# Softmax exponentials of the later routing half moved from the Scalar engine to a GpSimd power operation

A Trainium2 kernel in raw Bass, reviewed for correctness before it was run.

## The reference

~~~python
import numpy as np
import jax
import jax.numpy as jnp
def _softmax(x, axis=-1):
    return jax.nn.softmax(x, axis=axis)
def _gelu(x):
    return jax.nn.gelu(x, approximate=True)
def _silu(x):
    return jax.nn.silu(x)
def _sigmoid(x):
    return jax.nn.sigmoid(x)
def _layernorm(x, axis=-1, eps=1e-05):
    m = jnp.mean(x, axis=axis, keepdims=True)
    v = jnp.var(x, axis=axis, keepdims=True)
    return (x - m) / jnp.sqrt(v + eps)
def _scatter_add(tgt, idx, src, axis=0):
    return tgt.at[idx].add(src)
def _segment_sum(src, seg, n):
    return jax.ops.segment_sum(src, seg, n)
kernel_name = 'mk_seq_postln_d1_jaxref_r8_546702'
def setup_inputs(seed: int=0):
    np.random.seed(seed)
    _w = jnp.asarray
    def _L0_attn_setup():
        import jax, jax.numpy as jnp
        import numpy as np
        B, T, E, H, W = (2, 256, 128, 16, 128)
        D = E // H
        SCALE = 1.0 / float(np.sqrt(D))
        def _sliding_window_mask(t, window):
            i = jnp.arange(t)[:, None]
            j = jnp.arange(t)[None, :]
            return (j <= i) & (j >= i - window + 1)
        key = jax.random.key(seed)
        k1, k2, k3 = jax.random.split(key, 3)
        x = jax.random.normal(k1, (B, T, E), dtype=jnp.float32)
        w_qkv = jax.random.normal(k2, (3 * E, E), dtype=jnp.float32) * 0.02
        w_out = jax.random.normal(k3, (E, E), dtype=jnp.float32) * 0.02
        return {'x': x, 'w_qkv': w_qkv, 'w_out': w_out}
    _L0_attn_in = _L0_attn_setup()
    def _L0_ffn_setup():
        import jax, jax.numpy as jnp
        import numpy as np
        D, H, E, K = (128, 128, 8, 2)
        def _moe(x, router_w, w_in, b_in, w_out, b_out):
            B, S, Dm = x.shape
            T = B * S
            x2 = x.reshape(T, Dm)
            logits = x2 @ router_w
            probs = jax.nn.softmax(logits, axis=-1)
            top_p, top_e = jax.lax.top_k(probs, K)
            flat_e = top_e.reshape(-1)
            flat_p = top_p.reshape(-1)
            tok = jnp.repeat(jnp.arange(T), K)
            order = jnp.argsort(flat_e)
            se, sp, st = (flat_e[order], flat_p[order], tok[order])
            xd = x2[st]
            N = xd.shape[0]
            h = jnp.zeros((N, H), x.dtype)
            for e in range(E):
                m = (se == e)[:, None]
                h = h + jnp.where(m, jax.nn.gelu(xd @ w_in[e] + b_in[e]), 0.0)
            y = jnp.zeros((N, Dm), x.dtype)
            for e in range(E):
                m = (se == e)[:, None]
                y = y + jnp.where(m, h @ w_out[e] + b_out[e], 0.0)
            y = y * sp[:, None]
            out = jnp.zeros((T, Dm), x.dtype).at[st].add(y)
            return out.reshape(B, S, Dm)
        key = jax.random.key(seed)
        ks = jax.random.split(key, 5)
        s = lambda k, shape, scale: jax.random.normal(k, shape, dtype=jnp.float32) * scale
        return {'input_batch': s(ks[0], (2, 64, D), 1.0), 'router_w': s(ks[1], (D, E), D ** (-0.5)), 'w_in': s(ks[2], (E, D, H), D ** (-0.5)), 'b_in': jnp.zeros((E, H), jnp.float32), 'w_out': s(ks[3], (E, H, D), H ** (-0.5)), 'b_out': jnp.zeros((E, D), jnp.float32)}
    _L0_ffn_in = _L0_ffn_setup()
    _d = {'L0_attn_x': _L0_attn_in['x'], 'L0_attn_w_qkv': _L0_attn_in['w_qkv'], 'L0_attn_w_out': _L0_attn_in['w_out'], 'L0_ffn_router_w': _L0_ffn_in['router_w'], 'L0_ffn_w_in': _L0_ffn_in['w_in'], 'L0_ffn_b_in': _L0_ffn_in['b_in'], 'L0_ffn_w_out': _L0_ffn_in['w_out'], 'L0_ffn_b_out': _L0_ffn_in['b_out']}
    _x0 = _d['L0_attn_x']
    _d['L0_attn_x'] = jax.random.normal(jax.random.fold_in(jax.random.key(seed), 1), (8, 256, 128), dtype=_x0.dtype)
    del _x0
    return _d
def reference(L0_attn_x, L0_attn_w_qkv, L0_attn_w_out, L0_ffn_router_w, L0_ffn_w_in, L0_ffn_b_in, L0_ffn_w_out, L0_ffn_b_out):
    def _L0_attn_ref(x, w_qkv, w_out):
        import jax, jax.numpy as jnp
        import numpy as np
        B, T, E, H, W = (2, 256, 128, 16, 128)
        D = E // H
        SCALE = 1.0 / float(np.sqrt(D))
        def _sliding_window_mask(t, window):
            i = jnp.arange(t)[:, None]
            j = jnp.arange(t)[None, :]
            return (j <= i) & (j >= i - window + 1)
        b, t, e = x.shape
        qkv = x @ w_qkv.T
        q, k, v = jnp.split(qkv, 3, axis=-1)
        def to_heads(a):
            return a.reshape(b, t, H, D).transpose(0, 2, 1, 3)
        q, k, v = (to_heads(q), to_heads(k), to_heads(v))
        att = jnp.einsum('bhqd,bhkd->bhqk', q, k) * jnp.float32(SCALE)
        allowed = _sliding_window_mask(t, W)
        att = jnp.where(allowed[None, None], att, jnp.float32(-jnp.inf))
        att = jax.nn.softmax(att, axis=-1)
        out = jnp.einsum('bhqk,bhkd->bhqd', att, v)
        out = out.transpose(0, 2, 1, 3).reshape(b, t, e)
        return out @ w_out.T
    def _L0_ffn_ref(input_batch, router_w, w_in, b_in, w_out, b_out):
        import jax, jax.numpy as jnp
        import numpy as np
        D, H, E, K = (128, 128, 8, 2)
        def _moe(x, router_w, w_in, b_in, w_out, b_out):
            B, S, Dm = x.shape
            T = B * S
            x2 = x.reshape(T, Dm)
            logits = x2 @ router_w
            probs = jax.nn.softmax(logits, axis=-1)
            top_p, top_e = jax.lax.top_k(probs, K)
            flat_e = top_e.reshape(-1)
            flat_p = top_p.reshape(-1)
            tok = jnp.repeat(jnp.arange(T), K)
            order = jnp.argsort(flat_e)
            se, sp, st = (flat_e[order], flat_p[order], tok[order])
            xd = x2[st]
            N = xd.shape[0]
            h = jnp.zeros((N, H), x.dtype)
            for e in range(E):
                m = (se == e)[:, None]
                h = h + jnp.where(m, jax.nn.gelu(xd @ w_in[e] + b_in[e]), 0.0)
            y = jnp.zeros((N, Dm), x.dtype)
            for e in range(E):
                m = (se == e)[:, None]
                y = y + jnp.where(m, h @ w_out[e] + b_out[e], 0.0)
            y = y * sp[:, None]
            out = jnp.zeros((T, Dm), x.dtype).at[st].add(y)
            return out.reshape(B, S, Dm)
        return _moe(input_batch, router_w, w_in, b_in, w_out, b_out)
    x = L0_attn_x
    x = _layernorm(x + _L0_attn_ref(x, L0_attn_w_qkv, L0_attn_w_out), axis=-1)
    x = _layernorm(x + _L0_ffn_ref(x, L0_ffn_router_w, L0_ffn_w_in, L0_ffn_b_in, L0_ffn_w_out, L0_ffn_b_out), axis=-1)
    return x
_drawn_inputs = setup_inputs
def setup_inputs(seed=0):
    import zlib
    import numpy as np
    out = dict(_drawn_inputs(seed))
    spreads = {'L0_ffn_b_in': (0.0, 0.28), 'L0_ffn_b_out': (0.0, 0.1)}
    factors = {'L0_attn_w_qkv': 4.406, 'L0_attn_w_out': 3.755}
    for name, (base, spread) in spreads.items():
        noise = np.random.default_rng([zlib.crc32(name.encode()), seed]).standard_normal(out[name].shape)
        drawn = base * np.exp(spread * noise) if base else spread * noise
        out[name] = jnp.asarray(drawn.astype(out[name].dtype))
    for name, factor in factors.items():
        out[name] = (out[name] * factor).astype(out[name].dtype)
    return out
~~~

## The kernel before

This version passed the check below.

Parts that the change does not touch are left out, as marked.

~~~python
import concourse.bass as bass
from concourse import mybir
from contextlib import ExitStack
F32 = mybir.dt.float32
F32R = mybir.dt.float32r
BF16 = mybir.dt.bfloat16
ALU = mybir.AluOpType
ACT = mybir.ActivationFunctionType
X_AXIS = mybir.AxisListType.X
P = 128
B = 8
T = 256
E = 128
H = 16
D = E // H
NX = 8
PARTS = 3
PRODUCTS = ((0, 1), (0, 0), (0, 2), (1, 0), (1, 1), (2, 0))
ROWS = len(PRODUCTS) * D
KROWS = ROWS + PARTS
GB = 32
PAIRS = H // 2
QUADS = H // 4
TILES = B * T // P
CH = 512
CT = CH // P
NCH = B * T // CH
VW = 32
SCALE = 1.0 / float(D) ** 0.5
EPS = 1e-5
LOAD_WARM_UP = 8
WARM_UP = 30
MASKED = -(2.0 ** 100)
TWO_BF16_ONES = 1.0019378662109375
STACKS = 4
TURN_MAX, VALUES, S2, PV = 8, 12, 11, 15
COPY_O, TURN_O, TURN_ATTN, PROJECT_OUT, TURN_X1, LOGITS = 22, 23, 25, 26, 30, 31
PROJECT_QK = -14
LAST_S1, LAST_S2 = 8 * B - 1, 8 * B - 1 + S2
SCORE_JOBS = {0: (False, 0), 1: (True, 0), 2: (True, 2), 4: (False, 4), 5: (True, 4), 6: (True, 6)}
JOBS = 2 * len(SCORE_JOBS)
def batch_at(slot, offset):
    b, r = divmod(slot - offset, 8)
    return b if r == 0 and 0 <= b < B else None
def pair_at(slot):
    n = slot - S2
    return divmod(n, PAIRS) if 0 <= n < B * PAIRS else None
def quad_at(slot):
    n, r = divmod(slot - PV, 2)
    return divmod(n, QUADS) if r == 0 and 0 <= n < B * QUADS else None
def jobs_at(slot):
    b, r = divmod(slot, 8)
    if b >= B or r not in SCORE_JOBS:
        return None
    second, pair = SCORE_JOBS[r]
    return b, second, pair, b * JOBS + 2 * list(SCORE_JOBS).index(r)
def attention_moe(nc, x_t, x, wqkv_t, wout_t, router_w, w_in, b_in_t, w_out, b_out, out):
    scratch = nc.dram_tensor("scratch", [2, 2, ROWS, 2, PAIRS * T], BF16, kind="Internal").ap()
    with ExitStack() as ctx:
        def sb(name, shape, dt=F32):
            return ctx.enter_context(nc.sbuf_tensor(name, shape, dt))
        def sem(name):
            return ctx.enter_context(nc.semaphore(name))
        score_bank = [ctx.enter_context(nc.psum_tensor(f"score_bank{i}", [P, 512], F32)) for i in range(3)]
        st = ctx.enter_context(nc.psum_tensor("st", [P, 2, 512], F32))
        o_bank = ctx.enter_context(nc.psum_tensor("o_bank", [P, 512], F32))
        misc = [ctx.enter_context(nc.psum_tensor(f"misc{i}", [P, 512], F32)) for i in range(2)]
        hid_bank = [score_bank[0][:, :], score_bank[1][:, :]]
        y_bank = [score_bank[2][:, :], st[:, 0, :], st[:, 1, :], o_bank[:, :]]
        gate_bank, bias_bank = misc
        ident = sb("ident", [P, P])
        ident_bf = sb("ident_bf", [P, P], BF16)
        minus_bf = sb("minus_bf", [P, P], BF16)
        edges = sb("edges", [P, 3, 64], BF16)
        idle_rows = sb("idle_rows", [P, CH], BF16)
        half_power = sb("half_power", [P, CT])
        wqkv_sb = sb("wqkv_sb", [P, 3 * E])
        wout_sb = sb("wout_sb", [P, E])
        router_sb = sb("router_sb", [P, NX])
        b_in_sb = sb("b_in_sb", [P, NX])
        b_out_rows = sb("b_out_rows", [PARTS * GB, E])
        b_out_rest = sb("b_out_rest", [PARTS * GB, E])
        b_out_part = sb("b_out_part", [PARTS * GB, E], BF16)
        b_out_stack = sb("b_out_stack", [PARTS * GB, E], BF16)
        w_in_sb = sb("w_in_sb", [P, NX, P])
        w_in_hi = sb("w_in_hi", [P, NX, P], F32R)
        w_in_lo = sb("w_in_lo", [P, NX, P], F32R)
        w_out_sb = sb("w_out_sb", [P, NX, E])
        x_t_sb = sb("x_t_sb", [P, B * T])
        x_sb = sb("x_rows", [P, TILES, E])
        parts = [sb(f"parts{i}", [P, PARTS, 2, T], BF16) for i in range(2)]
        qs = [sb(f"qs{i}", [P, PAIRS, T], BF16) for i in range(STACKS)]
        ks = [sb(f"ks{i}", [P, PAIRS, T], BF16) for i in range(STACKS)]
        v_sb = [sb(f"v{i}", [P, 2, H, VW]) for i in range(2)]
        max_parts = [sb(f"max_parts{i}", [P, 2, 2, PARTS, PAIRS]) for i in range(2)]
        max_t = sb("max_t", [2 * PARTS * PAIRS, T], BF16)
        probs = [sb(f"probs{g}", [P, 3, 4, P]) for g in range(QUADS)]
        o_t = sb("o_t", [P, 2, T])
        inv_sum = sb("inv_sum", [P, 2, H])
        attn = sb("attn", [P, 2, E])
        attn_t = sb("attn_t", [P, T])
        resid = sb("resid", [P, 2, E])
        stats = sb("stats", [P, 2, 6])
        moments = sb("moments", [P, 2, 2])
        var_eps = sb("var_eps", [P, 2])
        rstd = sb("rstd", [P, 2])
        x1 = sb("x1_rows", [P, TILES, E])
        x1_t = sb("x1_t", [P, T])
        x1_hi = sb("x1_hi", [P, B * T], F32R)
        x1_lo = sb("x1_lo", [P, B * T], F32R)
        logits = sb("logits", [P, TILES, NX])
        route = [sb(f"route{i}", [P, TILES, NX]) for i in range(6)]
        row_stat = [sb(f"row_stat{i}", [P, TILES]) for i in range(6)]
        rank_w = sb("rank_w", [P, TILES, NX])
        gate = sb("gate", [P, TILES, NX])
        gate_rest = sb("gate_rest", [P, CT, NX])
        gate_parts = sb("gate_parts", [P, CT, PARTS, GB], BF16)
        gate_t = sb("gate_t", [PARTS * GB, CH], BF16)
        hid = [sb(f"hid{i}", [P, CH]) for i in range(2)]
        stats2 = sb("stats2", [P, CT, 6])
        moments2 = sb("moments2", [P, CT, 2])
        var2 = sb("var2", [P, CT])
        rstd2 = sb("rstd2", [P, CT])
        shift2 = sb("shift2", [P, CT])
        y_sb = sb("y_sb", [P, CT, E])
        qkv_w_loaded, out_w_loaded, moe_w_loaded = sem("qkv_w_loaded"), sem("out_w_loaded"), sem("moe_w_loaded")
        x_t_loaded = [sem(f"x_t_loaded{i}") for i in range(4)]
        x_loaded = sem("x_loaded")
        base_ready, consts_ready, half_ready = sem("base_ready"), sem("consts_ready"), sem("half_ready")
        idle_zeroed, ones_ready = sem("idle_zeroed"), sem("ones_ready")
        v_zeroed, v_ones = sem("v_zeroed"), sem("v_ones")
        qk_projected, v_projected = sem("qk_projected"), sem("v_projected")
        part_top, part_rest, part_mid, part_low = sem("part_top"), sem("part_rest"), sem("part_mid"), sem("part_low")
        scratch_written = [sem(f"scratch_written{i}") for i in range(2)]
        stacked = [sem(f"stacked{i}") for i in range(STACKS)]
        max_stacked = [sem(f"max_stacked{i}") for i in range(STACKS)]
        v_padded = sem("v_padded")
        scores_ready, maxima = sem("scores_ready"), sem("maxima")
        max_rested, max_split = sem("max_rested"), sem("max_split")
        max_turned, max_copied = sem("max_turned"), sem("max_copied")
        st_ready, exp_done, masked, pv_done = sem("st_ready"), sem("exp_done"), sem("masked"), sem("pv_done")
        o_copied, o_turned, sums_inverted, normed = sem("o_copied"), sem("o_turned"), sem("sums_inverted"), sem("normed")
        attn_turned, attn_copied, projected = sem("attn_turned"), sem("attn_copied"), sem("projected")
        resid_done, stats_done, moments_done = sem("resid_done"), sem("stats_done"), sem("moments_done")
        eps_added, rstd_done, x1_done = sem("eps_added"), sem("rstd_done"), sem("x1_done")
        x1_turned, x1_copied, x1_hi_done, x1_lo_done = sem("x1_turned"), sem("x1_copied"), sem("x1_hi_done"), sem("x1_lo_done")
        logits_ready, logits_copied = sem("logits_ready"), sem("logits_copied")
        w_hi_done, w_lo_done = sem("w_hi_done"), sem("w_lo_done")
        routing, route_shifted, route_exp, gate_done = sem("routing"), sem("route_shifted"), sem("route_exp"), sem("gate_done")
        rank_ready = sem("rank_ready")
        b_out_loaded = sem("b_out_loaded")
        b_out_zeroed, b_out_steps, gate_pad, gate_split = sem("b_out_zeroed"), sem("b_out_steps"), sem("gate_pad"), sem("gate_split")
        gate_turned, gate_copied, bias_ready = sem("gate_turned"), sem("gate_copied"), sem("bias_ready")
        hid_ready, gelu_done, y_ready, y_added = sem("hid_ready"), sem("gelu_done"), sem("y_ready"), sem("y_added")
        bias_added, stats2_done, moments2_done = sem("bias_added"), sem("stats2_done"), sem("moments2_done")
# ... lines 156 to 159 left out
        EARLY, LATE = slice(0, TILES // 2), slice(TILES // 2, TILES)
# ... lines 161 to 170 left out
                sp.dma_start(bass.AP(scratch.tensor, at, [[T, P], [step * E * T, len(places)], [1, T]]),
                             parts[b % 2][:, part, operand, :].unsqueeze(1).to_broadcast([P, len(places), T])).then_inc(scratch_written[b % 2], 16)
            def write_parts(b):
                if b >= 2:
                    sp.wait_ge(stacked[(b - 2) % STACKS], 64 * ((b - 2) // STACKS + 1))
                sp.wait_ge(part_top, b + 1)
                copies(b, 0, 0)
                copies(b, 1, 0)
                sp.wait_ge(part_mid, b + 1)
                copies(b, 0, 1)
                copies(b, 1, 1)
                sp.wait_ge(part_low, b + 1)
                q_at, k_at = PRODUCTS.index((2, 0)), len(PRODUCTS) + PRODUCTS.index((0, 2))
                at = scratch.offset + (b % 2 * 2 * len(PRODUCTS) + q_at) * E * T
                sp.dma_start(bass.AP(scratch.tensor, at, [[T, P], [(k_at - q_at) * E * T, 2], [1, T]]),
                             parts[b % 2][:, 2, :, :]).then_inc(scratch_written[b % 2], 16)
            def stack(b):
                sp.wait_ge(scratch_written[b % 2], 80 * (b // 2 + 1))
                if b >= STACKS:
                    sp.wait_ge(st_ready, PAIRS * (b - STACKS + 1))
                for i, operand in enumerate((qs, ks)):
                    for r in range(2):
                        sp.dma_start(operand[b % STACKS][64 * r:64 * r + ROWS, :, :],
                                     scratch[b % 2, i, :, r, :].rearrange("a (n t) -> a n t", n=PAIRS)).then_inc(stacked[b % STACKS], 16)
            def stack_max(b):
                sp.wait_ge(max_copied, b + 1)
                for r in range(2):
                    sp.dma_start(qs[b % STACKS][64 * r + ROWS:64 * r + KROWS, :, :],
                                 max_t[r * PARTS * PAIRS:(r + 1) * PARTS * PAIRS, :]).then_inc(max_stacked[b % STACKS], 16)
            sp.dma_start(wqkv_sb[:, :], wqkv_t).then_inc(qkv_w_loaded, 16)
            sp.dma_start(x_t_sb[:, 0:T], x_t[:, 0:T]).then_inc(x_t_loaded[0], 16)
            sp.dma_start(x_t_sb[:, T:2 * T], x_t[:, T:2 * T]).then_inc(x_t_loaded[1], 16)
            sp.dma_start(x_t_sb[:, 2 * T:4 * T], x_t[:, 2 * T:4 * T]).then_inc(x_t_loaded[2], 16)
            sp.wait_ge(b_out_zeroed, 1)
            for i in range(PARTS):
                sp.dma_start(b_out_rows[i * GB:i * GB + PARTS * NX, :],
                             bass.AP(b_out.tensor, b_out.offset, [[0, PARTS], [E, NX], [1, E]])).then_inc(b_out_loaded, 16)
            write_parts(0)
            sp.wait_ge(ones_ready, 1)
            stack(0)
            write_parts(1)
            sp.wait_ge(ones_ready, 2)
            stack(1)
            sp.dma_start(x_t_sb[:, 4 * T:B * T], x_t[:, 4 * T:B * T]).then_inc(x_t_loaded[3], 16)
            sp.dma_start(wout_sb[:, :], wout_t).then_inc(out_w_loaded, 16)
            sp.dma_start(router_sb[:, :], router_w).then_inc(moe_w_loaded, 16)
            sp.dma_start(b_in_sb[:, :], b_in_t).then_inc(moe_w_loaded, 16)
            sp.dma_start(x_sb[:, :, :], x.rearrange("(n p) e -> p n e", p=P)).then_inc(x_loaded, 16)
            sp.wait_ge(ones_ready, STACKS)
            for slot in range(LAST_S1 + 2):
                b = batch_at(slot, TURN_MAX)
                if b is not None:
                    stack_max(b)
                b = batch_at(slot, PROJECT_QK + 2)
                if b is not None:
                    write_parts(b)
                b = batch_at(slot, PROJECT_QK + 3)
                if b is not None:
                    stack(b)
                if slot == 3:
                    sp.dma_start(w_in_sb[:, :, :], w_in.rearrange("e d h -> d e h")).then_inc(moe_w_loaded, 16)
                    sp.dma_start(w_out_sb[:, :, :], w_out.rearrange("e h d -> h e d")).then_inc(moe_w_loaded, 16)
            for c in range(NCH):
                for half in range(2):
                    sp.wait_ge(y_normed, c * CT + 2 * half + 2)
                    at = c * CH + half * (CH // 2)
                    sp.dma_start(out[at:at + CH // 2, :].rearrange("(n p) e -> p n e", p=P),
                                 y_sb[:, 2 * half:2 * half + 2, :]).then_inc(stored[half], 16)
            for half in range(2):
                sp.wait_ge(stored[half], NCH * 16)
        @block.gpsimd
        def _(pool):
            pool.memset(b_out_rows[:, :], 0.0).then_inc(b_out_zeroed, 1)
            for m in (ident, ident_bf, minus_bf):
                pool.memset(m[:, :], 0.0).then_inc(base_ready, 1)
            pool.memset(edges[:, 0:2, :], 0.0).then_inc(base_ready, 1)
            pool.memset(edges[:, 2, :], MASKED).then_inc(base_ready, 1)
            pool.memset(half_power[:, :], -0.5).then_inc(half_ready, 1)
            pool.wait_ge(base_ready, 5)
            for m, one in ((minus_bf, -1.0), (ident_bf, 1.0)):
                pool.affine_select(out=m[:, :], in_=m[:, :], compare_op=ALU.not_equal, fill=one, base=0,
                                   pattern=[[-1, P]], channel_multiplier=1).then_inc(consts_ready, 1)
            for lo in (0, 64):
                pool.wait_ge(consts_ready, 2 + lo // 32)
                before, after = edges[lo:lo + 64, 0, :], edges[lo:lo + 64, 1, :]
                pool.affine_select(out=before, in_=before, compare_op=ALU.is_gt, fill=MASKED, base=0,
                                   pattern=[[1, 64]], channel_multiplier=-1).then_inc(consts_ready, 1)
                pool.affine_select(out=after, in_=after, compare_op=ALU.is_ge, fill=MASKED, base=0,
                                   pattern=[[-1, 64]], channel_multiplier=1).then_inc(consts_ready, 1)
            pool.wait_ge(consts_ready, 6)
            pool.affine_select(out=ident[:, :], in_=ident[:, :], compare_op=ALU.not_equal, fill=1.0, base=0,
                               pattern=[[-1, P]], channel_multiplier=1).then_inc(consts_ready, 1)
            for par in range(2):
                pool.memset(v_sb[par][:, :, :, :], 0.0).then_inc(v_zeroed, 1)
            pool.wait_ge(v_zeroed, 2)
            for par in range(2):
                for kt in range(2):
                    for s in range(2):
                        ones = v_sb[par][:, kt, :, :].rearrange("p (t s j) c -> p t s j c", t=2, s=2)[:, :, s, :, (D + 1) * s + D]
                        pool.memset(ones, 1.0).then_inc(v_ones, 1)
            for e in range(NX):
                pool.memset(rank_w[:, :, e:e + 1], float(NX - e)).then_inc(rank_ready, 1)
            pool.memset(gate_parts[:, :, :, :], 0.0).then_inc(gate_pad, 1)
            def stack_b_out():
                pool.wait_ge(b_out_loaded, 16 * PARTS)
                pool.tensor_copy(b_out_part[:, :], b_out_rows[:, :]).then_inc(b_out_steps, 1)
                pool.wait_ge(b_out_steps, 1)
                pool.tensor_tensor(b_out_rest[:, :], b_out_rows[:, :], b_out_part[:, :], ALU.subtract).then_inc(b_out_steps, 1)
                pool.tensor_copy(b_out_stack[0:GB, :], b_out_rows[0:GB, :]).then_inc(b_out_steps, 1)
                pool.wait_ge(b_out_steps, 3)
                pool.tensor_copy(b_out_part[:, :], b_out_rest[:, :]).then_inc(b_out_steps, 1)
                pool.wait_ge(b_out_steps, 4)
                pool.tensor_copy(b_out_stack[GB:2 * GB, :], b_out_rest[GB:2 * GB, :]).then_inc(b_out_steps, 1)
                pool.wait_ge(b_out_steps, 5)
                pool.tensor_tensor(b_out_stack[2 * GB:3 * GB, :], b_out_rest[2 * GB:3 * GB, :], b_out_part[2 * GB:3 * GB, :],
                                   ALU.subtract).then_inc(b_out_steps, 1)
                pool.wait_ge(b_out_steps, 6)
            def split_gates(c):
                def block(a):
                    return gate_parts[:, :, :, a * NX:(a + 1) * NX]
                def thrice(ap):
                    return ap.unsqueeze(2).to_broadcast([P, CT, PARTS, NX])
                own = gate[:, c * CT:(c + 1) * CT, :]
                pool.wait_ge(gate_done, 1 + c // 2)
                if c:
                    pool.wait_ge(gate_turned, c)
                pool.tensor_copy(block(0), thrice(own)).then_inc(gate_split, 1)
                pool.wait_ge(gate_split, c * 4 + 1)
                pool.tensor_tensor(gate_rest[:, :, :], own, gate_parts[:, :, 0, 0:NX], ALU.subtract).then_inc(gate_split, 1)
                pool.wait_ge(gate_split, c * 4 + 2)
                pool.tensor_copy(block(1), thrice(gate_rest[:, :, :])).then_inc(gate_split, 1)
                pool.wait_ge(gate_split, c * 4 + 3)
                pool.tensor_tensor(block(2), thrice(gate_rest[:, :, :]), block(1), ALU.subtract).then_inc(gate_split, 1)
            def first_deviation(b):
                pool.wait_ge(moments_done, 2 * b + 2)
                if b:
                    pool.wait_ge(x1_done, 2 * b)
                pool.tensor_scalar(var_eps[:, :], moments[:, :, 1], EPS, None, ALU.add).then_inc(eps_added, 1)
                pool.wait_ge(eps_added, b + 1)
                pool.tensor_tensor(rstd[:, :], var_eps[:, :], half_power[:, 0:2], ALU.pow).then_inc(rstd_done, 1)
            def mask_probs(b, g):
                pool.wait_ge(exp_done, PAIRS * b + 2 * g + 2)
                own, other = probs[g][:, 0:3:2, :, :], probs[g][:, 1, :, :]
                pool.affine_select(out=own, in_=own, compare_op=ALU.is_ge, fill=0.0, base=0,
                                   pattern=[[0, 2], [0, 4], [1, P]], channel_multiplier=-1).then_inc(masked, 1)
                pool.affine_select(out=other, in_=other, compare_op=ALU.is_gt, fill=0.0, base=0,
                                   pattern=[[0, 4], [-1, P]], channel_multiplier=1).then_inc(masked, 1)
            stack_b_out()
            pool.wait_ge(half_ready, 1)
            for slot in range(LAST_S2 + 2):
                b = batch_at(slot, PROJECT_OUT + 1)
                if b is not None:
                    first_deviation(b)
                n = quad_at(slot + PV - S2 - 2)
                if n is not None:
                    mask_probs(*n)
            pool.wait_ge(gate_pad, 1)
            split_gates(0)
            first_deviation(B - 1)
            def second_deviation(c):
                for half in range(2):
                    two = slice(2 * half, 2 * half + 2)
                    pool.wait_ge(moments2_done, c * CT + 2 * half + 2)
                    pool.tensor_scalar(var2[:, two], moments2[:, two, 1], EPS, None, ALU.add).then_inc(eps2_added, 1)
                    pool.wait_ge(eps2_added, c * 2 + half + 1)
                    pool.tensor_tensor(rstd2[:, two], var2[:, two], half_power[:, two], ALU.pow).then_inc(rstd2_done, 1)
            for c in range(NCH):
                if c + 1 < NCH:
                    split_gates(c + 1)
                second_deviation(c)
        @block.scalar
        def _(act):
            def exponentials(b, p):
                g = p // 2
                if p % 2 == 0 and b:
                    act.wait_ge(pv_done, QUADS * (b - 1) + g + 1)
                act.wait_ge(st_ready, PAIRS * b + p + 1)
                two = slice(2 * (p % 2), 2 * (p % 2) + 2)
                nc.scalar.activation(probs[g][:, :, two, :].rearrange("p k j c -> p j k c"),
                                     st[:, :, 0:3 * P].rearrange("p j (k c) -> p j k c", k=3), ACT.Exp, scale=SCALE).then_inc(exp_done, 1)
            def take_top(b):
                act.wait_ge(qk_projected, b + 1)
                if b >= 2:
                    act.wait_ge(scratch_written[b % 2], 80 * (b // 2))
                nc.scalar.activation(parts[b % 2][:, 0, :, :], projection_bank(b)[:, :].rearrange("p (a t) -> p a t", a=2), ACT.Copy).then_inc(part_top, 1)
            def take_middle(b):
                act.wait_ge(part_rest, b + 1)
                nc.scalar.activation(parts[b % 2][:, 1, :, :], projection_bank(b)[:, :].rearrange("p (a t) -> p a t", a=2), ACT.Copy).then_inc(part_mid, 1)
            def copy_max(b):
                act.wait_ge(max_turned, b + 1)
                if b:
                    act.wait_ge(max_stacked[(b - 1) % STACKS], 32 * ((b - 1) // STACKS + 1))
                nc.scalar.activation(max_t[:, :], misc[0][0:2 * PARTS * PAIRS, :].bitcast(BF16)[:, 0:T], ACT.Copy).then_inc(max_copied, 1)
            def pad_v(b):
                act.wait_ge(v_projected, b + 1)
                if b >= 2:
                    act.wait_ge(pv_done, QUADS * (b - 1))
                else:
                    act.wait_ge(v_ones, 8)
                for kt in range(2):
                    for s in range(2):
                        dst = v_sb[b % 2][:, kt, :, (D + 1) * s:(D + 1) * s + D].rearrange("p (t s j) c -> p t s j c", t=2, s=2)[:, :, s, :, :]
                        src = misc[1][:, kt * E:(kt + 1) * E].rearrange("p (t s j c) -> p t s j c", t=2, s=2, j=4)[:, :, s, :, :]
                        nc.scalar.activation(dst, src, ACT.Copy).then_inc(v_padded, 1)
            def copy_output(b):
                act.wait_ge(pv_done, QUADS * (b + 1))
                if b:
                    act.wait_ge(o_turned, b)
                nc.scalar.activation(o_t[:, :, :], o_bank[:, :].rearrange("p (t q) -> p t q", t=2), ACT.Copy).then_inc(o_copied, 1)
            def copy_attention(b):
                act.wait_ge(attn_turned, b + 1)
                if b:
                    act.wait_ge(projected, b)
                nc.scalar.activation(attn_t[:, :], misc[0][:, 0:T], ACT.Copy).then_inc(attn_copied, 1)
            def copy_x1(b):
                act.wait_ge(x1_turned, b + 1)
                if b:
                    act.wait_ge(x1_lo_done, b)
                    act.wait_ge(logits_ready, b)
                nc.scalar.activation(x1_t[:, :], misc[0][:, 0:T], ACT.Copy).then_inc(x1_copied, 1)
            def copy_logits(b):
                act.wait_ge(logits_ready, b + 1)
                nc.scalar.activation(logits[:, 2 * b:2 * b + 2, :],
                                     misc[0][:, 0:2 * NX].rearrange("p (n e) -> p n e", n=2), ACT.Copy).then_inc(logits_copied, 1)
            def route_exponentials(tiles, k):
                act.wait_ge(route_shifted, k)
                nc.scalar.activation(route[1][:, tiles, :], route[0][:, tiles, :], ACT.Exp).then_inc(route_exp, 1)
            for b in range(2):
                take_top(b)
                take_middle(b)
            for slot in range(LAST_S2 + 1):
                n = pair_at(slot)
                if n is not None:
                    exponentials(*n)
                for offset, piece in ((TURN_MAX, copy_max), (TURN_ATTN, copy_attention), (PROJECT_QK, take_top), (PROJECT_QK + 1, take_middle),
                                      (VALUES, pad_v), (COPY_O, copy_output), (TURN_X1, copy_x1), (LOGITS, copy_logits)):
                    b = batch_at(slot, offset)
                    if b is not None:
                        piece(b)
                if slot == LAST_S1 + 3:
                    route_exponentials(EARLY, 1)
            def gelu(c, e):
                n = c * NX + e
                act.wait_ge(hid_ready, n + 1)
                if n >= 2:
                    act.wait_ge(y_ready, n - 1)
                nc.scalar.activation(hid[e % 2][:, :], hid_bank[e % 2], ACT.Gelu_apprx_tanh,
                                     bias=b_in_sb[:, e:e + 1]).then_inc(gelu_done, 1)
            def copy_gates(c):
                act.wait_ge(gate_turned, c + 1)
                if c:
                    act.wait_ge(bias_ready, c)
                nc.scalar.activation(gate_t[:, :], gate_bank[0:PARTS * GB, :].bitcast(BF16)[:, 0:CH], ACT.Copy).then_inc(gate_copied, 1)
            def second_norm(c, n):
                if n == 0:
                    act.wait_ge(shift2_ready, c + 1)
                if n % 2 == 0 and c:
                    act.wait_ge(stored[n // 2], c * 16)
                nc.scalar.activation(y_sb[:, n, :], x1[:, c * CT + n, :], ACT.Identity, bias=shift2[:, n:n + 1], scale=rstd2[:, n:n + 1]).then_inc(y_normed, 1)
            gelu(0, 0)
            gelu(0, 1)
            copy_output(B - 1)
            gelu(0, 2)
            copy_x1(B - 2)
            gelu(0, 3)
            copy_logits(B - 2)
            gelu(0, 4)
            copy_attention(B - 1)
            gelu(0, 5)
            gelu(0, 6)
            copy_gates(0)
            gelu(0, 7)
            for e in range(NX):
                gelu(1, e)
                if e == 1:
                    copy_x1(B - 1)
                if e == 2:
                    copy_logits(B - 1)
                if e == 4:
                    route_exponentials(LATE, 2)
                if e == 5:
                    copy_gates(1)
                if e >= 4:
                    second_norm(0, e - 4)
            for c in range(2, NCH):
                for e in range(NX):
                    gelu(c, e)
                    if e == 5:
                        copy_gates(c)
                    if e >= 4:
                        second_norm(c - 1, e - 4)
        @block.vector
        def _(dve):
            links = 0
            def link(ins, meanwhile=None):
                nonlocal links
                links += 1
                ins.then_inc(routing, 1)
                if meanwhile:
                    meanwhile()
                dve.wait_ge(routing, links)
            def route_shift(tiles, last):
                wide = row_stat[0][:, tiles].unsqueeze(2).to_broadcast([P, TILES // 2, NX])
                dve.wait_ge(logits_copied, last + 1)
                link(nc.vector.tensor_reduce(row_stat[0][:, tiles], logits[:, tiles, :], X_AXIS, ALU.max))
                nc.vector.tensor_tensor(route[0][:, tiles, :], logits[:, tiles, :], wide, ALU.subtract).then_inc(route_shifted, 1)
            def choose(tiles, k, stage, meanwhile=None):
                def wide(ap):
                    return ap[:, tiles].unsqueeze(2).to_broadcast([P, TILES // 2, NX])
                def first_largest(p, one_hot):
                    r4 = route[4][:, tiles, :]
                    link(nc.vector.tensor_reduce(row_stat[3][:, tiles], p, X_AXIS, ALU.max), meanwhile)
                    link(nc.vector.tensor_tensor(r4, p, wide(row_stat[3]), ALU.is_equal), meanwhile)
                    link(nc.vector.tensor_tensor(r4, r4, rank_w[:, tiles, :], ALU.mult), meanwhile)
                    link(nc.vector.tensor_reduce(row_stat[4][:, tiles], r4, X_AXIS, ALU.max), meanwhile)
                    link(nc.vector.tensor_tensor(one_hot, r4, wide(row_stat[4]), ALU.is_equal), meanwhile)
                prob, first, rest_p, second = (route[i][:, tiles, :] for i in (0, 2, 3, 5))
                if stage == 0:
                    dve.wait_ge(route_exp, k)
                    dve.wait_ge(rank_ready, NX)
                    link(nc.vector.tensor_reduce(row_stat[1][:, tiles], route[1][:, tiles, :], X_AXIS, ALU.add), meanwhile)
                    link(nc.vector.reciprocal(row_stat[2][:, tiles], row_stat[1][:, tiles]), meanwhile)
                    link(nc.vector.tensor_tensor(prob, route[1][:, tiles, :], wide(row_stat[2]), ALU.mult), meanwhile)
                if stage == 1:
                    first_largest(prob, first)
                if stage == 2:
                    link(nc.vector.scalar_tensor_tensor(rest_p, first, -2.0, prob, ALU.mult, ALU.add), meanwhile)
                    first_largest(rest_p, second)
                if stage == 3:
                    link(nc.vector.tensor_tensor(second, second, first, ALU.add), meanwhile)
                    nc.vector.tensor_tensor(gate[:, tiles, :], second, prob, ALU.mult).then_inc(gate_done, 1)
                    dve.wait_ge(gate_done, k)
            def take_low(b):
                p = parts[b % 2]
                dve.wait_ge(part_mid, b + 1)
                nc.vector.tensor_tensor(p[:, 2, :, :], projection_bank(b)[:, :].rearrange("p (a t) -> p a t", a=2), p[:, 1, :, :],
                                        ALU.subtract).then_inc(part_low, 1)
            def take_maxima(b, second, pair, job):
                top = max_parts[b % 2][:, :, :, 0, :]
                if job % JOBS == 0 and b >= 2:
                    dve.wait_ge(max_turned, b - 1)
                for r in range(2):
                    dve.wait_ge(scores_ready, job + r + 1)
                    bank = score_bank[(job + r) % 3]
                    if second:
                        nc.vector.tensor_reduce(top[:, 1, r, pair:pair + 2], bank[:, 0:384].rearrange("p (h c) -> p h c", h=2),
                                                X_AXIS, ALU.max, negate=True).then_inc(maxima, 1)
                    else:
                        nc.vector.tensor_reduce(top[:, 0, r, pair:pair + 4], bank[:, :].rearrange("p (h c) -> p h c", h=4),
                                                X_AXIS, ALU.max, negate=True).then_inc(maxima, 1)
            def split_max(b):
                part = max_parts[b % 2]
                upper = upper_half(part[:, :, :, :, :])
                dve.wait_ge(maxima, JOBS * (b + 1))
                nc.vector.tensor_tensor(part[:, :, :, 1, :], part[:, :, :, 0, :], upper[:, :, :, 0, :], ALU.subtract).then_inc(max_rested, 1)
                dve.wait_ge(max_rested, b + 1)
                nc.vector.tensor_tensor(part[:, :, :, 2, :], part[:, :, :, 1, :], upper[:, :, :, 1, :], ALU.subtract).then_inc(max_split, 1)
            def normalise(b):
# ... lines 529 to 685 left out
            add_expert(1, 1)
            route_shift(LATE, B - 1)
            add_expert(1, 2)
            add_expert(1, 3)
            shares = iter([(e, n) for e in range(4, NX - 2) for n in range(CT)])
            for stage in range(4):
                choose(LATE, 2, stage, lambda: stage < 2 and add_tile(1, *next(shares)))
            for e, n in shares:
                add_tile(1, e, n)
# ... lines 695 to 990 left out
_OUT = (B, T, E)
def kernel(L0_attn_x, L0_attn_w_qkv, L0_attn_w_out, L0_ffn_router_w, L0_ffn_w_in, L0_ffn_b_in, L0_ffn_w_out, L0_ffn_b_out):
# ... lines 993 to 1015 left out
    args = [nc.dram_tensor(name, a.shape, F32, kind="ExternalInput").ap() for name, a in arrays.items()]
    args.append(nc.dram_tensor("out", (B * T, E), F32, kind="ExternalOutput").ap())
# ... lines 1018 to 1021 left out
~~~

## The change

The exponentials of the router softmax for the LATE token tiles no longer run on the Scalar engine between two gelus. GpSimd computes them instead as e raised to the shifted logits, from a constant tile `euler` and the `pow` operation that it already uses for the reciprocal deviations. This takes an `Exp` out of a run of gelus on the Scalar engine, together with the wait in front of it. The EARLY half stays where it was.

~~~diff
--- before.py
+++ after.py
@@ -27,8 +27,9 @@
 NCH = B * T // CH
 VW = 32
 SCALE = 1.0 / float(D) ** 0.5
 EPS = 1e-5
+EULER = 2.718281828459045
 LOAD_WARM_UP = 8
 WARM_UP = 30
 MASKED = -(2.0 ** 100)
 TWO_BF16_ONES = 1.0019378662109375
@@ -73,8 +74,9 @@
         minus_bf = sb("minus_bf", [P, P], BF16)
         edges = sb("edges", [P, 3, 64], BF16)
         idle_rows = sb("idle_rows", [P, CH], BF16)
         half_power = sb("half_power", [P, CT])
+        euler = sb("euler", [P, TILES // 2, NX])
         wqkv_sb = sb("wqkv_sb", [P, 3 * E])
         wout_sb = sb("wout_sb", [P, E])
         router_sb = sb("router_sb", [P, NX])
         b_in_sb = sb("b_in_sb", [P, NX])
@@ -245,8 +247,9 @@
                 pool.memset(m[:, :], 0.0).then_inc(base_ready, 1)
             pool.memset(edges[:, 0:2, :], 0.0).then_inc(base_ready, 1)
             pool.memset(edges[:, 2, :], MASKED).then_inc(base_ready, 1)
             pool.memset(half_power[:, :], -0.5).then_inc(half_ready, 1)
+            pool.memset(euler[:, :, :], EULER).then_inc(half_ready, 1)
             pool.wait_ge(base_ready, 5)
             for m, one in ((minus_bf, -1.0), (ident_bf, 1.0)):
                 pool.affine_select(out=m[:, :], in_=m[:, :], compare_op=ALU.not_equal, fill=one, base=0,
                                    pattern=[[-1, P]], channel_multiplier=1).then_inc(consts_ready, 1)
@@ -315,9 +318,9 @@
                                    pattern=[[0, 2], [0, 4], [1, P]], channel_multiplier=-1).then_inc(masked, 1)
                 pool.affine_select(out=other, in_=other, compare_op=ALU.is_gt, fill=0.0, base=0,
                                    pattern=[[0, 4], [-1, P]], channel_multiplier=1).then_inc(masked, 1)
             stack_b_out()
-            pool.wait_ge(half_ready, 1)
+            pool.wait_ge(half_ready, 2)
             for slot in range(LAST_S2 + 2):
                 b = batch_at(slot, PROJECT_OUT + 1)
                 if b is not None:
                     first_deviation(b)
@@ -337,8 +340,11 @@
             for c in range(NCH):
                 if c + 1 < NCH:
                     split_gates(c + 1)
                 second_deviation(c)
+                if c == 0:
+                    pool.wait_ge(route_shifted, 2)
+                    pool.tensor_tensor(route[1][:, LATE, :], euler[:, :, :], route[0][:, LATE, :], ALU.pow).then_inc(route_exp, 1)
         @block.scalar
         def _(act):
             def exponentials(b, p):
                 g = p // 2
@@ -445,10 +451,8 @@
                 if e == 1:
                     copy_x1(B - 1)
                 if e == 2:
                     copy_logits(B - 1)
-                if e == 4:
-                    route_exponentials(LATE, 2)
                 if e == 5:
                     copy_gates(1)
                 if e >= 4:
                     second_norm(0, e - 4)
~~~

## The check

The check is the build for the chip, then a run in the instruction-level simulator with its race detector on. The run must end, and the outputs must be finite and agree with the reference within bounds. The ways it can end:

A. it passes
B. a data race: two accesses to the same memory (SBUF, PSUM or DRAM) that nothing orders, a PSUM bank conflict among them
C. a semaphore race: a wait that different increments can meet, or an increment or clear that is not ordered with a wait and can change what the wait sees
D. deadlock or hang: instructions wait on each other for ever, whether the build finds the cycle, the simulator stops, or the run times out
E. NaN or inf turns up in an output or on the way
F. wrong values: finite, but they differ from the reference by more than the check allows
G. a read of memory that was never written or still holds another tile's data, or an access out of bounds
H. the build refuses the kernel: no space, an operand or instruction that the hardware rules do not allow, or a check of the builder such as low-precision accumulation
I. the chip stops the program with an error

## The review, before the run

**GpSimd queue order and deadlock (the place least to be trusted).** The new operation sits after `second_deviation(0)` and before `split_gates(2)`.
- `split_gates(2)` waits for `gate_done` at 1 + 2//2 = 2. That comes from `choose(LATE, 2, 3)`, which depends on `route_exp` at 2. The power operation is in front of this wait, so GpSimd does not block itself.
- `second_deviation(0)` waits for `moments2_done` at 2 and then 4. If the Vector engine produced those after `choose(LATE, ...)`, there would be a cycle.
- The Vector code for chunk 0's statistics is not shown, but the Scalar order fixes it. `second_norm(0, 0)` waits for `shift2_ready` at 1 and stands before `gelu(1, 5)`.
- `choose(LATE)` has 3 links in stage 0 and 5 in stage 1. They consume the 8 shares (4,0) to (5,3), so `add_tile(1, 5, n)` runs inside the loop and needs `gelu(1, 5)`.
- The earlier version passed, so chunk 0's shift precedes that share on the Vector engine. No shift call is visible from `add_expert(1, 1)` onward, so chunk 0's moments come before the loop.
- `route_shifted` reaches 2 right after `add_expert(1, 1)`. That point needs only GpSimd work already queued earlier: `first_deviation(B - 1)`, `split_gates(0)`, and possibly `split_gates(1)` and `second_deviation(0)`. No cycle is found.

**`route_exp` with two producers.** The Scalar engine gives the first increment (EARLY) and GpSimd the second.
- The Vector wait for 1 cannot be met by GpSimd's increment. GpSimd first waits for `route_shifted` at 2, and the Vector engine raises that only after `choose(EARLY)` has passed its wait. EARLY must precede it, because chunk 0's gates and bias depend on `gate_done` at 1.
- The wait for 2 needs both increments. The two are ordered through the chain Scalar, Vector, GpSimd.

**`route_shifted`.** The Vector engine raises it twice. The Scalar engine waits for 1 and GpSimd for 2. The second increment follows the Scalar engine's EARLY work through `route_exp`.

**`route[0]` and `route[1]`, LATE half.**
- The Vector subtraction writes `route[0]`. GpSimd reads it after `pool.wait_ge(route_shifted, 2)`.
- The Vector engine overwrites it as `prob` only after `dve.wait_ge(route_exp, k)` with k = 2.
- `route[1][:, LATE, :]` is written by GpSimd and read by the Vector engine after the same wait.
- The Scalar engine's EARLY write covers tiles 0 to 7 and GpSimd's covers 8 to 15, so the bytes are disjoint.

**`euler` and `half_ready`.** Both memsets increment the semaphore, and the wait is raised to 2. That wait stands before every later use on the same queue, so it covers completion of `euler` as well as `half_power`. No other waiter on `half_ready` is visible. A hidden wait for 1 would still pass.

**Ordering lost with the removed Scalar instruction.**
- The Scalar engine no longer waits for `route_shifted` at 2. Its following `second_norm(0, 0)` has its own `shift2_ready` wait, which also covers `rstd2` through the Vector engine. `y_sb` is first written there.
- The Vector engine no longer learns through `route_exp` that `gelu(1, 4)` was issued. Its shares read `y_bank`, which the tensor engine guards through `y_ready`. No visible consumer leaned on the old edge.

**Shapes and space.** TILES is 16, so `euler` is [128, 8, 8], matching both `route` slices. It adds 256 bytes per partition to roughly 156 KB, within the usable space. All operands are fp32 SBUF starting at partition 0, so GpSimd may touch them. `pow` through `pool.tensor_tensor` is already used for `rstd`.

**Numerics.** The base is positive and the exponents are at most 0, so the result lies in (0, 1] with no NaN. Rounding e to fp32 gives a relative error near 3e-8 per unit of exponent, about 2.4e-7 at an exponent of -8. The map stays monotone, so routing can change only at near-ties. The row maximum gives exactly 1, so the sum is never zero.

**Trip counts.** `if c == 0` runs once. `route_exponentials` is now called only for EARLY, so the total on `route_exp` remains 2.

Chances: A 0.90, B 0.02, C 0.02, D 0.03, E 0.005, F 0.01, G 0.005, H 0.01, I 0.

Forecast: A.

## The result

The version passed the check. It also gave the right result on a Trainium2 chip.

## An earlier try

An earlier version of this change deadlocked:

~~~text
DeadlockException: Deadlock detected!
simulate(): machine quiescent with 24 timeline(s) still parked — deadlock:
  core 0 I-1567: parked on SemWait { wait: SyncWait { sync_type: semaphore, id: 184, ant_name: Some("rstd2_done"), wait_mode: sem_ge_imm, wait_value: Some(2), wait_reg: None }, receive_overhead_ns: 7 }
  core 0 I-1569: parked on DeviceAcquire { device: Engine { engine: DVE, component: WAIT_STAGE }, role: OTHER, parts: DeviceParts { mask: 65535, mode: 0 } }
  core 0 I-1571: parked on DeviceAcquire { device: Engine { engine: DVE, component: WAIT_STAGE }, role: OTHER, parts: DeviceParts { mask: 65535, mode: 0 } }
  core 0 I-1573: parked on DeviceAcquire { device: Engine { engine: DVE, component: WAIT_STAGE }, role: OTHER, parts: DeviceParts { mask: 65535, mode: 0 } }
  core 0 I-209: parked on SemWait { wait: SyncWait { sync_type: semaphore, id: 185, ant_name: Some("y_normed"), wait_mode: sem_ge_imm, wait_value: Some(2), wait_reg: None }, receive_overhead_ns: 0 }
  core 0 I-4007: parked on DeviceAcquire { device: Engine { engine: PE, component: WAIT_STAGE }, role: OTHER, parts: DeviceParts { mask: 65535, mode: 0 } }
[cut]
~~~

From that version to this one:

~~~diff
--- before.py
+++ after.py
@@ -324,31 +324,32 @@
                 b = batch_at(slot, PROJECT_OUT + 1)
                 if b is not None:
                     first_deviation(b)
                 n = quad_at(slot + PV - S2 - 2)
                 if n is not None:
                     mask_probs(*n)
             pool.wait_ge(gate_pad, 1)
             split_gates(0)
             first_deviation(B - 1)
-            pool.wait_ge(route_shifted, 2)
-            pool.tensor_tensor(route[1][:, LATE, :], euler[:, :, :], route[0][:, LATE, :], ALU.pow).then_inc(route_exp, 1)
             def second_deviation(c):
                 for half in range(2):
                     two = slice(2 * half, 2 * half + 2)
                     pool.wait_ge(moments2_done, c * CT + 2 * half + 2)
                     pool.tensor_scalar(var2[:, two], moments2[:, two, 1], EPS, None, ALU.add).then_inc(eps2_added, 1)
                     pool.wait_ge(eps2_added, c * 2 + half + 1)
                     pool.tensor_tensor(rstd2[:, two], var2[:, two], half_power[:, two], ALU.pow).then_inc(rstd2_done, 1)
             for c in range(NCH):
                 if c + 1 < NCH:
                     split_gates(c + 1)
                 second_deviation(c)
+                if c == 0:
+                    pool.wait_ge(route_shifted, 2)
+                    pool.tensor_tensor(route[1][:, LATE, :], euler[:, :, :], route[0][:, LATE, :], ALU.pow).then_inc(route_exp, 1)
         @block.scalar
         def _(act):
             def exponentials(b, p):
                 g = p // 2
                 if p % 2 == 0 and b:
                     act.wait_ge(pv_done, QUADS * (b - 1) + g + 1)
                 act.wait_ge(st_ready, PAIRS * b + p + 1)
                 two = slice(2 * (p % 2), 2 * (p % 2) + 2)
                 nc.scalar.activation(probs[g][:, :, two, :].rearrange("p k j c -> p j k c"),
~~~

## Which parts matter

Each of these was run through the same check:

- the change without its part at lines 249 to 249 (from `pool.wait_ge(base_ready, 5)`) of the kernel before: deadlocked ("DeadlockException: Deadlock detected! / simulate(): machine quiescent with 18 timeline(s) still parked — deadlock: /   core 0 I-1060: parked on SemWait { wait: SyncWait { sync_type: semaphore, id: 132, ant_name: Some("scores_ready"), wait_mode: sem_ge_imm, wait_value: Some(25), wait_reg: None }, receive_overhead_ns: 7 }")
- the change without its part at lines 319 to 319 (from `pool.wait_ge(half_ready, 1)`) of the kernel before: passed the check
- the change without its part at lines 341 to 341 (from `@block.scalar`) of the kernel before: deadlocked ("DeadlockException: Deadlock detected! / simulate(): machine quiescent with 27 timeline(s) still parked — deadlock: /   core 0 I-1602: parked on SemWait { wait: SyncWait { sync_type: semaphore, id: 165, ant_name: Some("route_exp"), wait_mode: sem_ge_imm, wait_value: Some(2), wait_reg: None }, receive_overhead_ns: 11 }")

## Why

**Position of the power operation in the GpSimd queue.** This is what the outcome hangs on, and the earlier try decides it.

In that try GpSimd's queue held `split_gates(0)`, `first_deviation(B - 1)`, then `pool.wait_ge(route_shifted, 2)` and the power operation. Only after these came `split_gates(1)` and `second_deviation(0)`. The run ended with a wait for `rstd2_done` at 2, and the next parked instructions stand in the DVE wait stage.

`second_deviation(0)` raises `rstd2_done` once per half, so 2 is its second half. On GpSimd that increment stood behind the wait for `route_shifted`. On the Vector engine the second `route_shifted` comes from `route_shift(LATE, B - 1)`. That call must stand behind the wait for `rstd2_done`, since otherwise GpSimd would have been released. Each engine held what the other waited for.

The final version moves only these two lines, to `if c == 0:` behind `second_deviation(c)`, and it passes. The move therefore accounts for the deadlock, although the printed tool text is cut before any GpSimd line.

**The limit on the other side.** `split_gates(2)` waits for `gate_done` at 1 + 2 // 2 = 2. The Vector engine raises that at the end of `choose(LATE, 2, 3)`, which stands behind `dve.wait_ge(route_exp, k)` with k = 2. If the power operation stood behind `split_gates(2)`, GpSimd would wait for gates that wait for the power operation. By the code that closes a cycle too (not run). `split_gates(1)` needs `gate_done` at only 1, which is the EARLY half. The window runs from the end of `second_deviation(0)` to the start of `split_gates(2)`, and the change lies inside it.

**Count on `route_exp`.** Scalar gives one increment for EARLY and GpSimd gives one for LATE. The run without the power operation stops with a wait for `route_exp` at 2, as the count says. Keeping the Scalar call as well would make three increments and two writers of `route[1][:, LATE, :]` (not run).

GpSimd's increment cannot pass for the EARLY one. It follows `route_shifted` at 2, which follows `choose(EARLY)` on the Vector engine by way of the gates of chunk 0.

**Data in `route`.** GpSimd reads `route[0]` LATE after the Vector subtraction signals `route_shifted`. The Vector engine reads `route[1]` LATE, and overwrites `route[0]` LATE with the probabilities, only after `route_exp` at 2. The race detector reported nothing.

**`euler` and `half_ready`.** Two memsets increment and the wait is 2. Leaving out only the memset deadlocked: one increment remained against a wait for 2. The visible parked wait was `scores_ready` at 25, which is job 24 with r = 0, the first score wait of batch 2. That is far from the cause, because GpSimd had stopped before its slot loop and never masked a probability. The run says nothing about reading an unwritten `euler`, since the power operation was never reached.

Leaving the wait at 1 passed, so the raised wait was not needed for this check. On GpSimd the memset stands long before the power operation, and both cover all 128 partitions. By the Trainium skill, "GPSIMD Engine Reference", each core then reads only partitions of `euler` that it wrote itself. No run shows on what grounds the detector accepted it.

**Numbers.** The base is positive and the exponents are at most 0, so the results lie in (0, 1] and the row maximum gives 1. The outputs agreed in the simulator and on the chip. The error of the power operation itself was not printed, so its margin is unknown.

## On a chip

A simulator pass does not show how closely the chip's GpSimd `pow` follows the simulator's; nothing shown gives its accuracy. This version gave the right result on a Trainium2 chip, which does not measure that accuracy, and no chip run is reported for the variant that keeps `pool.wait_ge(half_ready, 1)`.

## The review in hindsight

The forecast was right. The step that decided it was the GpSimd queue order: the power operation "is in front of this wait" in `split_gates(2)`, and `second_deviation(0)` does not depend on the LATE routing.

The review put chunk 0's moments before the loop on the Vector engine by counting links against shares and using `second_norm(0, 0)` before `gelu(1, 5)`. The earlier try confirms that order: the Vector engine's wait for `rstd2_done` at 2 stands before `route_shift(LATE, B - 1)`.

One link was softer than it read. "No shift call is visible from `add_expert(1, 1)` onward" does not rule out a shift made inside a helper. The review also wrote that `route_shifted` at 2 needs "possibly `split_gates(1)` and `second_deviation(0)`". For `second_deviation(0)` that "possibly" was in fact the hard requirement that fixes the earliest place for the new wait; no run shows whether `split_gates(1)` is needed too.

On `half_ready`, the remark "A hidden wait for 1 would still pass" was about some other, unprinted wait; the run that kept the printed wait at 1 passed, but does not test that remark.

## What to carry to other kernels

When work moves to another engine's in-order queue, list what stands behind its new wait in that queue, and check that the producer of the awaited value needs none of it. Do the same in the other direction for the waits that need the moved result. Together they give an earliest and a latest place, and here a wait put two calls too early deadlocked. A count that no longer matches its wait can also surface as a parked wait far away, as `scores_ready` did when a memset with its increment was missing.
